# A change to a kernel

A Trainium2 kernel in raw Bass. Each change is traced through the code before it is run; then its result is given, and at the end why.

## The inputs

The reference program's inputs, by name, type and shape:

~~~text
x: float32 [6250, 256]
src: int32 [100000]
dst: int32 [100000]
edge_attr_2: float32 [100000, 2]
edge_weight: float32 [100000]
L0_gnn_W: float32 [256, 8, 32]
L0_gnn_att_src: float32 [8, 32]
L0_gnn_att_dst: float32 [8, 32]
L0_gnn_bias: float32 [256]
L1_gnn_W1: float32 [256, 512]
L1_gnn_b1: float32 [512]
L1_gnn_gamma1: float32 [512]
L1_gnn_beta1: float32 [512]
L1_gnn_W2: float32 [512, 256]
L1_gnn_b2: float32 [256]
L1_gnn_gamma2: float32 [256]
L1_gnn_beta2: float32 [256]
L2_gnn_W: float32 [256, 256]
L2_gnn_b: float32 [256]
L3_gnn_W_forward: float32 [64, 256]
L3_gnn_W_reverse: float32 [64, 256]
L3_gnn_attn_forward: float32 [1, 4, 64]
~~~

## The kernel

This version passes the check below. Parts that the changes do not touch are left out, as marked.

~~~python
from contextlib import ExitStack
import numpy as np
import concourse.bass as bass
from concourse import mybir
F32 = mybir.dt.float32
I32 = mybir.dt.int32
ALU = mybir.AluOpType
ACT = mybir.ActivationFunctionType
AXX = mybir.AxisListType.X
P = 128
NODES = 6250
EDGES = 100000
FEAT = 256
NODE_TILES = -(-NODES // P)
NODES_PAD = NODE_TILES * P
FULL_TILES = NODES // P
TAIL_ROWS = NODES - FULL_TILES * P
CHUNKS = -(-EDGES // P)
EDGES_PAD = CHUNKS * P
STEPS = CHUNKS + NODE_TILES - 1
GROUP = 16
GROUPS = -(-STEPS // GROUP)
LOT = 7
LOTS = NODE_TILES // LOT
STEPS_PAD = GROUPS * GROUP
# ... lines 26 to 31 left out
HIDDEN = 512
ROW3 = 2 * OUT3 + 2 * HEADS3
# ... lines 34 to 38 left out
SLOTS = 60
AHEAD = SLOTS - (NODE_TILES - 1)
HOTS = 12
HOTS_EARLY = 8
EDGE_BANKS = 8
# ... lines 44 to 49 stand in the diff
        self.sem, self.base, self.n, self.by = sem, base, n, by
        self.up = (sem, by)
    def __call__(self, k):
# ... lines 53 to 57 left out
class Named(Span):
    def __init__(self, sem, base, names, rounds):
        super().__init__(sem, base, len(names) * rounds, 1)
        self.names, self.given = names, 0
    def at(self, name, k=0):
# ... lines 63 to 67 left out
class Signal:
    def __init__(self, sem, by=1):
        self.sem, self.by, self.given = sem, by, 0
    def take(self, n):
        span = Span(self.sem, self.given, n, self.by)
        self.given += n * self.by
        return span
    def named(self, names, rounds=1):
        names = names.split()
        span = Named(self.sem, self.given, names, rounds)
        self.given += len(names) * rounds
        return span
def inside(i, n):
    return 0 <= i < n
def bcast(ap, axis, shape):
    return ap.unsqueeze(axis).to_broadcast(shape)
def node_rows(table, a, b):
    return table.rearrange("(t p) f -> p t f", p=P)[:, a:b, :]
def lot(view, a):
# ... lines 87 to 136 stand in the diff
        t.then_inc(*self.stat.up)
        e.wait_ge(*self.stat(i))
        for j in self.tiles(i):
            t = e.bn_aggr(self.moments[:, j % self.ring_n, :], self.stats[:, j % self.ring_n, :])
# ... lines 141 to 148 stand in the diff
        e.wait_ge(*self.root(i))
        e.reciprocal(self.rstd[:, self.ring(i)], self.rstd[:, self.ring(i)]).then_inc(*self.inverse.up)
        e.wait_ge(*self.inverse(i))
        e.scalar_tensor_tensor(out=self.off[:, self.ring(i)], in0=self.moments[:, self.ring(i), 0], scalar=-1.0,
                               in1=self.rstd[:, self.ring(i)], op0=ALU.mult, op1=ALU.mult).then_inc(*self.shift.up)
    def scale_of(self, e, i):
        e.wait_ge(*self.shift(i))
        for j in self.tiles(i):
            k = j % self.ring_n
            t = e.activation(self.view[:, j, :], self.view[:, j, :], ACT.Identity, scale=self.rstd[:, k:k + 1],
                             bias=self.off[:, k:k + 1])
        t.then_inc(*self.scaled.up)
def build(nc, io):
    ctx = ExitStack()
    with ctx:
        def sb(name, width, dt=F32, rows=P):
            return ctx.enter_context(nc.sbuf_tensor(name, [rows, width], dt))
        def signal(name, by=1):
            return Signal(ctx.enter_context(nc.semaphore(name)), by)
        def dram(name, shape, dt=F32):
# ... lines 169 to 175 stand in the diff
        reg_w = sb("reg_w", 7 * HIDDEN)
        src_idx = sb("src_idx", STEPS_PAD, I32)
        dst_loc = sb("dst_loc", STEPS_PAD)
        edge_w = sb("edge_w", STEPS_PAD)
# ... lines 180 to 184 left out
        ident = sb("ident", P)
        iota_row = sb("iota_row", P)
        adst = sb("adst", NODE_TILES * HEADS0)
        dinv = sb("dinv", NODE_TILES)
        small = sb("small", 512)
        psum = [ctx.enter_context(nc.psum_tensor(f"bank{k}", [P, 512], F32)) for k in range(8)]
        tab_h0 = dram("tab_h0", [NODES_PAD, ROW0])
        tab_x1 = dram("tab_x1", [NODES_PAD, FEAT])
        tab_h2 = dram("tab_h2", [NODES_PAD, FEAT])
        tab_x2 = dram("tab_x2", [NODES_PAD, FEAT])
        tab_h3 = dram("tab_h3", [NODES_PAD, ROW3])
# ... lines 196 to 199 left out
        x_sb = reg_x[:, 0:NODE_TILES * FEAT].rearrange("p (t f) -> p t f", f=FEAT)
        acc = reg_acc[:, :].rearrange("p (t f) -> p t f", f=ACC_W)
# ... lines 202 to 208 stand in the diff
        s_rowload = signal("rows_loaded", 16)
        s_store = signal("stores", 16)
        s_edge_rows = signal("edge_rows_loaded", 16)
        s_lot = [signal(f"x_lot{k}_loaded", 16) for k in range(LOTS)]
        s_stage = [signal(f"stage{k}_stored", 16) for k in range(2)]
# ... lines 214 to 217 left out
        s_turned, s_turned2 = signal("tile_turned"), signal("hidden_turned")
        s_kept, s_kept2 = signal("tile_kept"), signal("hidden_kept")
        s_product, s_product2 = signal("dense_product"), signal("dense_product2")
        s_taken, s_taken2 = signal("product_taken"), signal("product2_taken")
        s_row_turned, s_row_kept = signal("edge_row_turned"), signal("edge_row_kept")
        norm_a = [signal(f"norm_{n}") for n in ("stats", "moments", "root", "inverse", "shift", "scaled")]
        norm_b = [signal(f"norm2_{n}") for n in ("stats", "moments", "root", "inverse", "shift", "scaled")]
# ... lines 225 to 230 left out
        s_mean, s_bias, s_residual = signal("mean_made"), signal("bias_added"), signal("residual_added")
        s_degree, s_gamma, s_beta = signal("degree_scaled"), signal("gamma_scaled"), signal("beta_added")
        s_cleared, s_hidden = signal("sums_cleared"), signal("hidden_made")
        s_hid_in, s_hid_v = signal("hidden_root"), signal("hidden_normed")
# ... lines 235 to 287 left out
        pre_ends, pre_rows, pre_loads = s_ends.take(1), s_rowload.take(3), s_load.take(3)
        pre_store, edge_rows = s_store.take(3), s_edge_rows.take(2 * STEP_BLOCKS)
        src_kept = s_store.take(1)
        x_lots = [s_lot[a].take(2 if a == LOTS - 1 else 1) for a in range(LOTS)]
# ... lines 292 to 298 stand in the diff
            n = i - FIRST_PIECE
            if not inside(n, 4 * STEP_BLOCKS):
# ... lines 301 to 309 left out
        def load_x(e, lots, tail_clear):
            for a in range(LOTS):
                full = slice(a * LOT, min((a + 1) * LOT, FULL_TILES))
                e.dma_start(x_sb[:, full, :], x_rows[:, full, :]).then_inc(*lots[a].up)
# ... lines 314 to 457 left out
            e.tensor_copy(iota_row[:, :], small_i).then_inc(*pre_v.done("iota_row"))
# ... lines 459 to 461 left out
            e.tensor_scalar(ident[:, :], iota_row[:, :], part, None, ALU.is_equal).then_inc(*pre_v.done("ident"))
# ... lines 463 to 557 left out
        def slot_rows(e, t):
            v = e.snap(slot_regs[t % GROUP], min_val=0, max_val=(SLOTS - 1) * FEAT)
            return scratch[:, bass.DynSlice(v, FEAT)]
# ... lines 561 to 571 left out
        def cut(width, rows=P):
# ... lines 573 to 846 left out
        def heads_vector(e):
# ... lines 848 to 871 left out
            for i in range(STEPS_PAD):
# ... lines 873 to 875 left out
                e.wait_ge(*ch_a.at("weights", g))
                e.tensor_tensor(v, v, bcast(row[:, FEAT:ROW0], 2, [P, H, D]), ALU.mult).then_inc(*weighted0.up)
# ... lines 878 to 886 left out
        bias0 = reg_w[:, 0:FEAT]
        m0_v = v_order.named("x_tail degree den recip dinv")
# ... lines 889 to 895 stand in the diff
            v = lot(sums, a).rearrange("p t (h d) -> p t h d", h=n_heads)
            return e.tensor_tensor(v, v, bcast(lot(factors, a), 3, [P, LOT, n_heads, FEAT // n_heads]), ALU.mult)
        src_by_chunk = s_rowload.take(1)
        def close0_sync(e):
            heads_over(e)
            e.wait_ge(*src_kept.end)
            e.dma_start(src_idx[:, 0:CHUNKS], io["src_cols"]).then_inc(*src_by_chunk.up)
            load_x(e, x_lots0, m0_v.at("x_tail"))
            for a in range(LOTS):
                e.wait_ge(*degree0(a))
                e.dma_start(store_lot(tab_x1, a), lot(sums, a)).then_inc(*x1_stored.up)
        def close0_vector(e):
            heads_over(e)
            e.memset(x_sb[:, FULL_TILES, :], 0.0).then_inc(*m0_v.done("x_tail"))
            e.tensor_scalar(dinv[:, :], acc[:, :, FEAT + HEADS0], 1.0, None, ALU.add).then_inc(*m0_v.done("degree"))
# ... lines 911 to 951 left out
        ring_hots = scratch[:, SLOTS * FEAT:SLOTS * FEAT + HOTS * P].rearrange("p (s f) -> p s f", f=P)
        class EdgePass:
            def __init__(self, table, weighted):
                self.table, self.weighted = table, weighted
                self.got = [s_slot[k].take(len(range(k, CHUNKS, AHEAD))) for k in range(AHEAD)]
                self.product, self.added = s_edge.take(STEPS), s_added.take(STEPS)
                if weighted:
                    self.hot = s_hot.take(STEPS)
                else:
                    self.far, self.hot4 = s_far.take(STEPS), s_hot4.take(-(-STEPS // 4))
            def gpsimd(self, e):
                for j in range(CHUNKS):
                    if j >= AHEAD:
                        e.wait_ge(*self.product(j - AHEAD))
# ... lines 966 to 983 stand in the diff
                        e.wait_ge(*self.hot(i))
                    else:
# ... lines 986 to 1104 stand in the diff
        attn_row = reg_w[0:HEADS3, 8 * FEAT:8 * FEAT + OUT3]
        turner = reg_w[0:OUT3, 2112:2112 + OUT3 + HEADS3]
        w3 = reg_w[:, 2200:2200 + 2 * ROW3].rearrange("p (k f) -> p k f", k=2)
        loads2 = s_load.take(8)
# ... lines 1109 to 1119 stand in the diff
            for out, name in ((bias2, "b2"), (gamma2, "gamma2"), (beta2, "beta2"), (bias_l2, "b_l2")):
                e.dma_start(out, io[name].partition_broadcast(P)).then_inc(*loads2.up)
            e.dma_start(wl2, io["w_l2"].rearrange("(k p) f -> p k f", p=P)).then_inc(*loads2.up)
# ... lines 1123 to 1132 stand in the diff
            for d in range(2):
                for k in range(2):
                    e.matmul(psum[1 + 2 * d + k][:, 0:OUT3 + HEADS3], raw[:, d, k * P:(k + 1) * P], turner, start=True,
                             stop=True).then_inc(*w3_t.done(f"w{d}{k}"))
        def weights3_vector(e):
            e.wait_ge(*w3_t.at("attn"))
            e.tensor_copy(turner[:, OUT3:OUT3 + HEADS3], psum[0][0:OUT3, 0:HEADS3]).then_inc(*w3_v.done("attn"))
            e.tensor_copy(turner[:, 0:OUT3], ident[0:OUT3, 0:OUT3]).then_inc(*w3_v.done("turner"))
            for d in range(2):
                for k in range(2):
                    bank = psum[1 + 2 * d + k]
                    e.wait_ge(*w3_t.at(f"w{d}{k}"))
                    e.tensor_copy(w3[:, k, d * OUT3:(d + 1) * OUT3], bank[:, 0:OUT3])
                    t = e.tensor_copy(w3[:, k, 2 * OUT3 + d * HEADS3:2 * OUT3 + (d + 1) * HEADS3],
# ... lines 1147 to 1279 stand in the diff
        reverse = reg_b[:, 512:512 + 4 * OUT3].rearrange("p (s f) -> p s f", s=4)
        message = reg_b[:, 768:768 + 4 * OUT3].rearrange("p (s f) -> p s f", s=4)
        weight3 = reg_b[:, 2048:2048 + 3 * GROUP * HEADS3].rearrange("p (g t h) -> p g t h", g=3, h=HEADS3)
        part_score = reg_b[:, 2304:2304 + 2 * GROUP * HEADS3].rearrange("p (k t h) -> p k t h", k=2, h=HEADS3)
# ... lines 1284 to 1298 left out
        reversed3, mixed3 = s_reverse.take(STEPS_PAD), s_mixed.take(STEPS_PAD)
        wkept3, weighted3 = s_weights_kept.take(STEPS_PAD), s_weighted.take(STEPS_PAD)
# ... lines 1301 to 1307 stand in the diff
            e.wait_ge(*dense_l3.turned.end)
            e.wait_ge(*taken_l3.end)
# ... lines 1310 to 1343 left out
        def mix_scalar(e):
            close3_over(e)
            def weights(g):
# ... lines 1347 to 1350 left out
            def hot(i):
                if i >= 12:
                    e.wait_ge(*product3(i - 12))
                e.activation(hots3[:, i % 12, :], iota_row[:, :], ACT.Abs, scale=-1.0,
                             bias=dst_loc[:, i:i + 1]).then_inc(*far3.up)
                if i % 4 == 3:
                    four = hots3[:, (i - 3) % 12:(i - 3) % 12 + 4, :]
# ... lines 1358 to 1381 left out
        def mix_vector(e):
# ... lines 1383 to 1418 left out
                    e.tensor_copy(tops[:, g, :], top_bank[:, 256:256 + HEADS3]).then_inc(*cm_v.done("kept"))
# ... lines 1420 to 1450 left out
            for i in range(STEPS_PAD):
# ... lines 1452 to 1456 left out
                e.tensor_tensor(scaled3[:, s, 0:FEAT].rearrange("p (h d) -> p h d", h=HEADS3),
                                bcast(message[:, s, :], 1, [P, HEADS3, OUT3]),
                                bcast(weight3[:, g % 3, k, :], 2, [P, HEADS3, OUT3]),
                                ALU.mult).then_inc(*weighted3.up)
# ... lines 1461 to 1472 left out
        out_rows = io["out"][0:FULL_TILES * P, :].rearrange("(t p) f -> p t f", p=P)
        f3_v = v_order.named("picked below den den_eps recip factor")
# ... lines 1475 to 1481 stand in the diff
        def close4_vector(e):
            e.wait_ge(*added3.end)
# ... lines 1484 to 1492 left out
            e.tensor_tensor(factor, factor, bcast(tops[:, GROUPS - 1, :], 1, [P, NODE_TILES, HEADS3]),
                            ALU.subtract).then_inc(*f3_v.done("below"))
# ... lines 1495 to 1530 left out
        def close4_sync(e):
            for a in range(LOTS):
                full = slice(a * LOT, min((a + 1) * LOT, FULL_TILES))
                e.wait_ge(*norm3.scaled(a))
                e.dma_start(out_rows[:, full, :], x_sb[:, full, :]).then_inc(*out_stored.up)
            e.dma_start(io["out"][FULL_TILES * P:NODES, :],
                        x_sb[0:TAIL_ROWS, FULL_TILES, :]).then_inc(*out_stored.up)
            e.wait_ge(*out_stored.end)
        block = ctx.enter_context(nc.Block())
        @block.tensor
# ... lines 1541 to 1551 stand in the diff
        def _(e):
            prep_vector(e)
# ... lines 1554 to 1567 stand in the diff
        @block.scalar
        def _(e):
            prep_scalar(e)
# ... lines 1571 to 1580 stand in the diff
            close4_scalar(e)
        @block.gpsimd
        def _(e):
# ... lines 1584 to 1589 left out
            e.wait_ge(*h2_stored.end)
            edges2.gpsimd(e)
            close2_gpsimd(e)
            e.wait_ge(*x2_stored.end)
# ... lines 1594 to 1643 left out
~~~

## The check

Each version is built for the chip and then run in the instruction-level simulator with its race detector on. The run must end, and the outputs must be finite and agree with the reference within bounds. A version can fail by a data race, a semaphore race, a deadlock, NaN or inf, wrong values, a read of memory that it has not written, or a refusal by the build. The simulator fills memory that was never written with NaN and refuses most reads of bytes that still belong to an earlier tile.

## Change 1, to the kernel above

~~~diff
--- before.py
+++ after.py
@@ -44,6 +44,12 @@
 BANKS = 6
 LAG = 2
 ROW_OF_SLOTS = 32
+BODY = CHUNKS // GROUP * GROUP + GROUP
+FREE_AT = (CHUNKS - SLOTS) % SLOTS * FEAT
+FREE_W = (SLOTS - CHUNKS + BODY - NODE_TILES + 1) * FEAT
+TAIL_BANK = 6
+LOTS4 = [(a, min(a + 4, NODE_TILES)) for a in range(0, NODE_TILES, 4)]
+LOTS7 = [(a, a + LOT) for a in range(0, NODE_TILES, LOT)]
 NI, NF = 4, 3
 class Span:
     def __init__(self, sem, base, n, by):
@@ -87,50 +93,53 @@
     return view[:, a * LOT:(a + 1) * LOT, :]
 def store_lot(table, a):
     return node_rows(table, a * LOT, (a + 1) * LOT)
+def some(view, lot4):
+    return view[:, lot4[0]:lot4[1], :]
 class Dense:
-    def __init__(self, signals, source, k_chunks, weights, width, ring, banks, ident, psum):
+    def __init__(self, signals, source, k_chunks, weights, width, ring, turn_banks, banks, ident):
         turned, kept, product = signals
         self.turned, self.kept, self.product = (s.take(NODE_TILES) for s in (turned, kept, product))
         self.source, self.k_chunks, self.weights, self.width = source, k_chunks, weights, width
         self.ring, self.ident = ring.rearrange("p (s f) -> p s f", s=2), ident
-        self.turn_banks, self.banks = [psum[b] for b in banks[:2]], [psum[b] for b in banks[2:]]
+        self.turn_banks, self.banks = turn_banks, banks
+    def turn_bank(self, j):
+        return self.turn_banks[j % len(self.turn_banks)]
     def turn(self, e, j):
-        if j >= 2:
-            e.wait_ge(*self.kept(j - 2))
+        if j >= len(self.turn_banks):
+            e.wait_ge(*self.kept(j - len(self.turn_banks)))
         for k in range(self.k_chunks):
-            t = e.transpose(self.turn_banks[j % 2][:, k * P:(k + 1) * P], self.source(j)[:, k * P:(k + 1) * P],
+            t = e.transpose(self.turn_bank(j)[:, k * P:(k + 1) * P], self.source(j)[:, k * P:(k + 1) * P],
                             self.ident[:, :])
         t.then_inc(*self.turned.up)
     def keep(self, e, j):
         e.wait_ge(*self.turned(j))
         if j >= 2:
             e.wait_ge(*self.product(j - 2))
-        e.copy(self.ring[:, j % 2, :], self.turn_banks[j % 2][:, 0:self.k_chunks * P]).then_inc(*self.kept.up)
+        e.copy(self.ring[:, j % 2, :], self.turn_bank(j)[:, 0:self.k_chunks * P]).then_inc(*self.kept.up)
     def multiply(self, e, j, taken):
         e.wait_ge(*self.kept(j))
-        if j >= 2:
-            e.wait_ge(*taken(j - 2))
+        if j >= len(self.banks):
+            e.wait_ge(*taken(j - len(self.banks)))
         for k in range(self.k_chunks):
             t = e.matmul(self.out(j), self.ring[:, j % 2, k * P:(k + 1) * P], self.weights[:, k, :],
                          start=k == 0, stop=k == self.k_chunks - 1)
         t.then_inc(*self.product.up)
     def out(self, j):
-        return self.banks[j % 2][:, 0:self.width]
+        return self.banks[j % len(self.banks)][:, 0:self.width]
 class Norm:
-    def __init__(self, signals, size, view, at, eps):
-        self.n = NODE_TILES // size
-        self.stat, self.moment, self.root, self.inverse, self.shift, self.scaled = (s.take(self.n) for s in signals)
-        self.size, self.view, self.eps = size, view, eps
-        self.ring_n = 2 * LOT
-        n = self.ring_n
+    def __init__(self, signals, lots, ring_n, view, at, eps):
+        self.lots, self.ring_n, self.view, self.eps = lots, ring_n, view, eps
+        self.back = ring_n // (lots[0][1] - lots[0][0])
+        self.stat, self.moment, self.root, self.inverse, self.shift, self.scaled = (s.take(len(lots)) for s in signals)
+        n = ring_n
         self.stats = at[:, 0:n * 6].rearrange("p (t k) -> p t k", k=6)
         self.moments = at[:, n * 6:n * 8].rearrange("p (t k) -> p t k", k=2)
         self.rstd, self.off = at[:, n * 8:n * 9], at[:, n * 9:n * 10]
     def tiles(self, i):
-        return range(i * self.size, (i + 1) * self.size)
+        return range(*self.lots[i])
     def ring(self, i):
-        a = i * self.size % self.ring_n
-        return slice(a, a + self.size)
+        a, b = self.lots[i]
+        return slice(a % self.ring_n, a % self.ring_n + b - a)
     def moment_of(self, e, i):
         for j in self.tiles(i):
             t = e.bn_stats(self.stats[:, j % self.ring_n, :], self.view[:, j, :])
@@ -141,8 +150,8 @@
         t.then_inc(*self.moment.up)
     def root_of(self, e, i):
         e.wait_ge(*self.moment(i))
-        if i >= self.ring_n // self.size:
-            e.wait_ge(*self.scaled(i - self.ring_n // self.size))
+        if i >= self.back:
+            e.wait_ge(*self.scaled(i - self.back))
         e.activation(self.rstd[:, self.ring(i)], self.moments[:, self.ring(i), 1], ACT.Sqrt,
                      bias=self.eps).then_inc(*self.root.up)
     def inverse_of(self, e, i):
@@ -169,7 +178,8 @@
             return nc.dram_tensor(name, shape, dt, kind="Internal").ap()
         reg_x = sb("reg_x", max(NODE_TILES * FEAT, 3 * GROUP * (ROW0 + 1)))
         reg_acc = sb("reg_acc", NODE_TILES * ACC_W)
-        scratch = sb("scratch", SLOTS * FEAT + HOTS * P)
+        scratch = sb("scratch", SLOTS * FEAT + HOTS * P + 160)
+        ring16 = scratch[:, SLOTS * FEAT + HOTS * P:SLOTS * FEAT + HOTS * P + 160]
         reg_a = scratch[:, 0:3 * GROUP * ROW3]
         reg_b = scratch[:, 3 * GROUP * ROW3:3 * GROUP * ROW3 + 7488]
         cap = scratch[:, 3 * GROUP * ROW3 + 7488:3 * GROUP * ROW3 + 7488 + STEPS_PAD]
@@ -202,7 +212,7 @@
         sums = acc[:, :, 0:FEAT]
         x_rows = io["x"][0:FULL_TILES * P, :].rearrange("(t p) f -> p t f", p=P)
         eps_col = small[:, 440:441]
-        rings_a, rings_b = reg_b[:, 6700:6840], reg_b[:, 6850:6990]
+        rings_a = reg_b[:, 6700:6840]
         recip = reg_b[:, 7000:7000 + NODE_TILES * HEADS0].rearrange("p (t h) -> p t h", h=HEADS0)
         s_load = signal("loads", 16)
         s_ends = signal("ends_loaded", 16)
@@ -292,7 +302,7 @@
         stored = [s_stage[k].take(len(range(k, LOTS, 2))) for k in range(2)]
         row_turned, row_kept = s_row_turned.take(7 * STEP_BLOCKS), s_row_kept.take(7 * STEP_BLOCKS)
         dense0 = Dense((s_turned, s_kept, s_product), lambda j: x_sb[:, j, :], 2, w0, ACC_W,
-                       reg_w[:, 1056:1056 + 4 * P], (0, 1, 2, 3), ident, psum)
+                       reg_w[:, 1056:1056 + 4 * P], psum[0:2], psum[2:4], ident)
         h_taken = s_taken.take(NODE_TILES)
         FIRST_PIECE = 12
         def piece(i):
@@ -889,7 +899,7 @@
         m0_a = a_order.named("degree_root")
         x_lots0 = [s_lot[a].take(2 if a == LOTS - 1 else 1) for a in range(LOTS)]
         mean0, biased0, residual0 = s_mean.take(LOTS), s_bias.take(LOTS), s_residual.take(LOTS)
-        norm0 = Norm(norm_a, LOT, x_sb, rings_a, eps_col)
+        norm0 = Norm(norm_a, LOTS7, 14, x_sb, rings_a, eps_col)
         degree0 = s_degree.take(LOTS)
         x1_stored = s_store.take(LOTS)
         def weighted_mean(e, a, factors, n_heads):
@@ -966,18 +976,24 @@
                     e.indirect_dma_start(
                         ring_rows[:, j % SLOTS, :], None, self.table,
                         bass.IndirectOffsetOnAxis(ap=src_idx[:, j:j + 1], axis=0)).then_inc(*self.got[j % AHEAD].up)
-            def scalar(self, e):
-                for i in range(STEPS):
+            def bank(self, i):
+                return psum[TAIL_BANK + i % 2 if i >= BODY else i % EDGE_BANKS][:, 0:FEAT]
+            def tail(self, n, per):
+                return range(min(BODY + n * per, STEPS), min(BODY + (n + 1) * per, STEPS))
+            def tiles_done(self, n, per):
+                return self.added(self.tail(n, per)[-1] if self.tail(n, per) else STEPS - 1)
+            def scalar(self, e, steps):
+                for i in steps:
                     if i >= HOTS:
                         e.wait_ge(*self.product(i - HOTS))
                     e.activation(ring_hots[:, i % HOTS, :], iota_row[:, :], ACT.Abs, scale=-1.0,
                                  bias=dst_loc[:, i:i + 1]).then_inc(*self.far.up)
                     if i % 4 == 3 or i == STEPS - 1:
-                        some = ring_hots[:, i // 4 * 4 % HOTS:i % HOTS + 1, :]
+                        four = ring_hots[:, i // 4 * 4 % HOTS:i % HOTS + 1, :]
                         e.wait_ge(*self.far(i))
-                        e.activation(some, some, ACT.Relu, scale=-1.0, bias=1.0).then_inc(*self.hot4.up)
-            def tensor(self, e):
-                for i in range(STEPS):
+                        e.activation(four, four, ACT.Relu, scale=-1.0, bias=1.0).then_inc(*self.hot4.up)
+            def tensor(self, e, steps):
+                for i in steps:
                     if i % GROUP == 0:
                         load_slots(e, i)
                     if self.weighted:
@@ -986,119 +1002,121 @@
                         e.wait_ge(*self.hot4(i // 4))
                     if i < CHUNKS:
                         e.wait_ge(*self.got[i % AHEAD](i // AHEAD))
-                    if i >= EDGE_BANKS:
+                    if i >= BODY:
+                        e.wait_ge(*self.added(i - 2))
+                    elif i >= EDGE_BANKS:
                         e.wait_ge(*self.added(i - EDGE_BANKS))
-                    e.matmul(psum[i % EDGE_BANKS][:, 0:FEAT], ring_hots[:, i % HOTS, :], slot_rows(e, i),
+                    e.matmul(self.bank(i), ring_hots[:, i % HOTS, :], slot_rows(e, i),
                              start=True, stop=True).then_inc(*self.product.up)
-            def weighted_hot(self, e, i):
-                if i >= HOTS:
-                    e.wait_ge(*self.product(i - HOTS))
-                e.tensor_scalar(ring_hots[:, i % HOTS, :], iota_row[:, :], dst_loc[:, i:i + 1], edge_w[:, i:i + 1],
-                                ALU.is_equal, ALU.mult).then_inc(*self.hot.up)
-            def vector(self, e):
-                if self.weighted:
-                    for i in range(HOTS_EARLY):
-                        self.weighted_hot(e, i)
-                for i in range(STEPS):
-                    if self.weighted and i + HOTS_EARLY < STEPS:
-                        self.weighted_hot(e, i + HOTS_EARLY)
+            def weighted_hots(self, e, steps):
+                for i in steps:
+                    if i >= HOTS:
+                        e.wait_ge(*self.product(i - HOTS))
+                    e.tensor_scalar(ring_hots[:, i % HOTS, :], iota_row[:, :], dst_loc[:, i:i + 1],
+                                    edge_w[:, i:i + 1], ALU.is_equal, ALU.mult).then_inc(*self.hot.up)
+            def vector(self, e, steps):
+                for i in steps:
+                    if self.weighted:
+                        self.weighted_hots(e, range(i + HOTS_EARLY, min(i + HOTS_EARLY + 1, STEPS)))
                     if i % GROUP == 0:
                         load_tiles(e, "vector", i)
                     e.wait_ge(*self.product(i))
                     if i:
                         e.wait_ge(*self.added(i - 1))
                     v = sums_of(e, i, 0, FEAT)
-                    e.tensor_tensor(v, v, psum[i % EDGE_BANKS][:, 0:FEAT], ALU.add).then_inc(*self.added.up)
+                    e.tensor_tensor(v, v, self.bank(i), ALU.add).then_inc(*self.added.up)
         w1 = reg_w[:, 0:2 * HIDDEN].rearrange("p (k f) -> p k f", k=2)
         w2 = reg_w[:, 2 * HIDDEN:4 * HIDDEN].rearrange("p (k f) -> p k f", k=4)
         bias1, gamma1, beta1 = (reg_w[:, (4 + k) * HIDDEN:(5 + k) * HIDDEN] for k in range(3))
         loads1 = s_load.take(5)
         edges1 = EdgePass(tab_x1, False)
-        turn_ring = reg_a[:, 0:4 * P]
-        hid = reg_a[:, 1024:1024 + 4 * HIDDEN].rearrange("p (s f) -> p s f", s=4)
-        dense1 = Dense((s_turned, s_kept, s_product), lambda j: sums[:, j, :], 2, w1, HIDDEN, turn_ring, (0, 1, 2, 3),
-                       ident, psum)
-        dense2 = Dense((s_turned2, s_kept2, s_product2), lambda j: hid[:, j % 4, :], 4, w2, FEAT,
-                       reg_a[:, 3072:3072 + 8 * P], (4, 5, 6, 7), ident, psum)
-        hid_v = s_hid_v.named("hidden stats moments inverse normed gamma beta", 1)
+        free = scratch[:, FREE_AT:FREE_AT + FREE_W]
+        hid = free[:, 0:3 * HIDDEN].rearrange("p (s f) -> p s f", s=3)
+        dense1 = Dense((s_turned, s_kept, s_product), lambda j: sums[:, j, :], 2, w1, HIDDEN,
+                       free[:, 3 * HIDDEN:4 * HIDDEN], psum[0:1], psum[1:3], ident)
+        dense2 = Dense((s_turned2, s_kept2, s_product2), lambda j: hid[:, j % 3, :], 4, w2, FEAT,
+                       free[:, 4 * HIDDEN:6 * HIDDEN], psum[3:4], psum[4:6], ident)
         taken1, taken2 = s_taken.take(NODE_TILES), s_taken2.take(NODE_TILES)
         stat1, moment1, inverse1, shift1, gamma1_done, beta1_done = (
             s.take(NODE_TILES) for s in (norm_a[0], norm_a[1], norm_a[3], norm_a[4], s_gamma, s_beta))
         root1, hidden = s_hid_in.take(NODE_TILES), s_hidden.take(NODE_TILES)
-        h2_stored = s_store.take(LOTS)
-        ring1 = norm0
+        h2_stored = s_store.take(len(LOTS4))
+        stats1 = ring16[:, 0:12].rearrange("p (t k) -> p t k", k=6)
+        moments1 = ring16[:, 12:16].rearrange("p (t k) -> p t k", k=2)
+        rstd1 = ring16[:, 16:18]
+        PER1 = 2
+        SPREAD1 = -(-(STEPS - BODY) // PER1)
         def pass1_sync(e):
             e.wait_ge(*x1_stored.end)
             e.dma_start(w1, io["w1"].rearrange("(k p) f -> p k f", p=P)).then_inc(*loads1.up)
             e.dma_start(w2, io["w2"].rearrange("(k p) f -> p k f", p=P)).then_inc(*loads1.up)
             for out, name in ((bias1, "b1"), (gamma1, "gamma1"), (beta1, "beta1")):
                 e.dma_start(out, io[name].partition_broadcast(P)).then_inc(*loads1.up)
-        def pass1_over(e):
-            e.wait_ge(*edges1.added.end)
+        def close1_tensor(e):
             e.wait_ge(*loads1.end)
-        def close1_tensor(e):
-            pass1_over(e)
-            for i in range(NODE_TILES + 7):
-                if inside(i - 7, NODE_TILES):
-                    dense2.multiply(e, i - 7, taken2)
-                if inside(i - 5, NODE_TILES):
-                    e.wait_ge(*hidden(i - 5))
-                    dense2.turn(e, i - 5)
+            for i in range(NODE_TILES + 3):
+                edges1.tensor(e, edges1.tail(i, PER1))
+                if inside(i - 3, NODE_TILES):
+                    e.wait_ge(*hidden(i - 3))
+                    dense2.turn(e, i - 3)
+                if inside(i, NODE_TILES):
+                    e.wait_ge(*edges1.tiles_done(i, PER1))
+                    dense1.turn(e, i)
+                if inside(i - 1, NODE_TILES):
+                    dense1.multiply(e, i - 1, taken1)
+                if inside(i - 3, NODE_TILES):
+                    dense2.multiply(e, i - 3, taken2)
+        def close1_scalar(e):
+            e.wait_ge(*edges1.added(BODY - 1))
+            for i in range(NODE_TILES + 3):
+                if i % 2 == 0 and i < SPREAD1:
+                    edges1.scalar(e, edges1.tail(i // 2 + HOTS_EARLY // 4, 4))
+                if inside(i - 3, NODE_TILES):
+                    dense2.keep(e, i - 3)
+                if inside(i, NODE_TILES):
+                    dense1.keep(e, i)
                 if inside(i - 2, NODE_TILES):
-                    dense1.multiply(e, i - 2, taken1)
-                if inside(i, NODE_TILES):
-                    dense1.turn(e, i)
-        def close1_scalar(e):
-            pass1_over(e)
-            for i in range(NODE_TILES + 8):
-                if inside(i - 8, NODE_TILES):
-                    j = i - 8
-                    e.wait_ge(*dense2.product(j))
-                    e.mul(sums[:, j, :], dense2.out(j), dinv[:, j:j + 1]).then_inc(*taken2.up)
-                if inside(i - 6, NODE_TILES):
-                    dense2.keep(e, i - 6)
-                if inside(i - 4, NODE_TILES):
-                    h = hid[:, (i - 4) % 4, :]
-                    e.wait_ge(*beta1_done(i - 4))
+                    h = hid[:, (i - 2) % 3, :]
+                    e.wait_ge(*beta1_done(i - 2))
                     e.activation(h, h, ACT.Relu).then_inc(*hidden.up)
+                if inside(i - 1, NODE_TILES):
+                    k = (i - 1) % 2
+                    e.wait_ge(*moment1(i - 1))
+                    if i >= 3:
+                        e.wait_ge(*shift1(i - 3))
+                    e.activation(rstd1[:, k:k + 1], moments1[:, k, 1:2], ACT.Sqrt, bias=eps_col).then_inc(*root1.up)
                 if inside(i - 3, NODE_TILES):
-                    k = (i - 3) % ring1.ring_n
-                    e.wait_ge(*moment1(i - 3))
-                    e.activation(ring1.rstd[:, k:k + 1], ring1.moments[:, k, 1:2], ACT.Sqrt,
-                                 bias=eps_col).then_inc(*root1.up)
+                    e.wait_ge(*dense2.product(i - 3))
+                    e.mul(sums[:, i - 3, :], dense2.out(i - 3), dinv[:, i - 3:i - 2]).then_inc(*taken2.up)
+        def close1_vector(e):
+            e.wait_ge(*loads1.end)
+            for i in range(NODE_TILES + 2):
+                edges1.vector(e, edges1.tail(i, PER1))
                 if inside(i - 1, NODE_TILES):
-                    dense1.keep(e, i - 1)
-        def close1_vector(e):
-            pass1_over(e)
-            for i in range(3, NODE_TILES + 4):
-                if inside(i - 4, NODE_TILES):
-                    j = i - 4
-                    h, k = hid[:, j % 4, :], j % ring1.ring_n
+                    j = i - 1
+                    h, k = hid[:, j % 3, :], j % 2
+                    e.wait_ge(*dense1.product(j))
+                    if j >= 3:
+                        e.wait_ge(*dense2.turned(j - 3))
+                    e.scalar_tensor_tensor(out=h, in0=dense1.out(j), scalar=dinv[:, j:j + 1], in1=bias1, op0=ALU.mult,
+                                           op1=ALU.add).then_inc(*taken1.up)
+                    e.wait_ge(*taken1(j))
+                    e.bn_stats(stats1[:, k, :], h).then_inc(*stat1.up)
+                    e.wait_ge(*stat1(j))
+                    e.bn_aggr(moments1[:, k, :], stats1[:, k, :]).then_inc(*moment1.up)
                     e.wait_ge(*root1(j))
-                    e.reciprocal(ring1.rstd[:, k:k + 1], ring1.rstd[:, k:k + 1]).then_inc(*inverse1.up)
+                    e.reciprocal(rstd1[:, k:k + 1], rstd1[:, k:k + 1]).then_inc(*inverse1.up)
                     e.wait_ge(*inverse1(j))
-                    e.tensor_scalar(h, h, ring1.moments[:, k, 0:1], ring1.rstd[:, k:k + 1], ALU.subtract,
+                    e.tensor_scalar(h, h, moments1[:, k, 0:1], rstd1[:, k:k + 1], ALU.subtract,
                                     ALU.mult).then_inc(*shift1.up)
                     e.wait_ge(*shift1(j))
                     e.tensor_tensor(h, h, gamma1, ALU.mult).then_inc(*gamma1_done.up)
                     e.wait_ge(*gamma1_done(j))
                     e.tensor_tensor(h, h, beta1, ALU.add).then_inc(*beta1_done.up)
-                if inside(i - 3, NODE_TILES):
-                    j = i - 3
-                    h, k = hid[:, j % 4, :], j % ring1.ring_n
-                    e.wait_ge(*dense1.product(j))
-                    if j >= 4:
-                        e.wait_ge(*dense2.turned(j - 4))
-                    e.scalar_tensor_tensor(out=h, in0=dense1.out(j), scalar=dinv[:, j:j + 1], in1=bias1, op0=ALU.mult,
-                                           op1=ALU.add).then_inc(*taken1.up)
-                    e.wait_ge(*taken1(j))
-                    e.bn_stats(ring1.stats[:, k, :], h).then_inc(*stat1.up)
-                    e.wait_ge(*stat1(j))
-                    e.bn_aggr(ring1.moments[:, k, :], ring1.stats[:, k, :]).then_inc(*moment1.up)
         def close1_sync(e):
-            for a in range(LOTS):
-                e.wait_ge(*taken2(a * LOT + LOT - 1))
-                e.dma_start(store_lot(tab_h2, a), lot(sums, a)).then_inc(*h2_stored.up)
+            for n, (a, b) in enumerate(LOTS4):
+                e.wait_ge(*taken2(b - 1))
+                e.dma_start(node_rows(tab_h2, a, b), sums[:, a:b, :]).then_inc(*h2_stored.up)
         bias2, gamma2, beta2, bias_l2 = (reg_w[:, k * FEAT:(k + 1) * FEAT] for k in (0, 1, 2, 5))
         wl2 = reg_w[:, 3 * FEAT:5 * FEAT].rearrange("p (k f) -> p k f", k=2)
         raw = reg_w[0:OUT3, 6 * FEAT:8 * FEAT].rearrange("p (d f) -> p d f", d=2)
@@ -1109,11 +1127,12 @@
         edges2 = EdgePass(tab_h2, False)
         w3_t = t_order.named("attn w00 w01 w10 w11")
         w3_v = v_order.named("attn turner w3")
+        N4 = len(LOTS4)
         degree2, biased2, gamma2_done, beta2_done, residual2, cleared2 = (
-            s.take(LOTS) for s in (s_degree, s_bias, s_gamma, s_beta, s_residual, s_cleared))
-        norm_g = Norm(norm_a, LOT, sums, rings_a, eps_col)
-        norm_x = Norm(norm_b, LOT, x_sb, rings_b, eps_col)
-        x2_stored = s_store.take(LOTS)
+            s.take(N4) for s in (s_degree, s_bias, s_gamma, s_beta, s_residual, s_cleared))
+        norm_g = Norm(norm_a, LOTS4, 16, sums, ring16, eps_col)
+        norm_x = Norm(norm_b, LOTS4, 16, x_sb, free[:, 0:160], eps_col)
+        x2_stored = s_store.take(N4)
         def pass2_sync(e):
             e.wait_ge(*taken2.end)
             e.wait_ge(*beta1_done.end)
@@ -1123,10 +1142,8 @@
             e.dma_start(raw[:, 0, :], io["w_fwd"]).then_inc(*loads2.up)
             e.dma_start(raw[:, 1, :], io["w_rev"]).then_inc(*loads2.up)
             e.dma_start(attn_row, io["attn"]).then_inc(*loads2.up)
-        def pass2_over(e):
-            e.wait_ge(*edges2.added.end)
+        def weights3_tensor(e):
             e.wait_ge(*loads2.end)
-        def weights3_tensor(e):
             e.transpose(psum[0][0:OUT3, 0:HEADS3], attn_row,
                         ident[0:HEADS3, 0:HEADS3]).then_inc(*w3_t.done("attn"))
             e.wait_ge(*w3_v.at("turner"))
@@ -1147,133 +1164,138 @@
                                       bank[:, OUT3:OUT3 + HEADS3])
             t.then_inc(*w3_v.done("w3"))
         def close2_tensor(e):
-            pass2_over(e)
+            for i in range(N4):
+                edges2.tensor(e, edges2.tail(i, 4))
             weights3_tensor(e)
         def close2_scalar(e):
-            pass2_over(e)
-            for i in range(LOTS + 9):
-                if inside(i - 10, LOTS):
-                    norm_x.scale_of(e, i - 10)
-                if inside(i - 8, LOTS):
-                    norm_x.root_of(e, i - 8)
-                if inside(i - 4, LOTS):
-                    norm_g.scale_of(e, i - 4)
-                if inside(i - 3, LOTS):
-                    norm_g.root_of(e, i - 3)
-                if inside(i, LOTS):
-                    for j in range(i * LOT, (i + 1) * LOT):
+            for i in range(N4 + 4):
+                edges2.scalar(e, edges2.tail(i + HOTS_EARLY // 4, 4))
+                if inside(i - 4, N4):
+                    norm_x.scale_of(e, i - 4)
+                if inside(i - 1, N4):
+                    norm_g.root_of(e, i - 1)
+                if inside(i, N4):
+                    e.wait_ge(*edges2.tiles_done(i, 4))
+                    for j in range(*LOTS4[i]):
                         t = e.mul(sums[:, j, :], sums[:, j, :], dinv[:, j:j + 1])
                     t.then_inc(*degree2.up)
-            norm_x.scale_of(e, LOTS - 1)
+                if inside(i - 1, N4):
+                    norm_g.scale_of(e, i - 1)
+                if inside(i - 3, N4):
+                    norm_x.root_of(e, i - 3)
         def close2_vector(e):
-            pass2_over(e)
+            e.wait_ge(*loads2.end)
+            for i in range(N4 + 4):
+                if inside(i - 4, N4):
+                    norm_x.inverse_of(e, i - 4)
+                edges2.vector(e, edges2.tail(i, 4))
+                if inside(i - 1, N4):
+                    e.wait_ge(*biased2(i - 1))
+                    norm_g.moment_of(e, i - 1)
+                if inside(i - 3, N4):
+                    x = some(x_sb, LOTS4[i - 3])
+                    e.wait_ge(*beta2_done(i - 3))
+                    e.scalar_tensor_tensor(out=x, in0=some(sums, LOTS4[i - 3]), scalar=0.0, in1=x, op0=ALU.max,
+                                           op1=ALU.add).then_inc(*residual2.up)
+                if inside(i - 1, N4):
+                    norm_g.inverse_of(e, i - 1)
+                if inside(i - 3, N4):
+                    e.wait_ge(*residual2(i - 3))
+                    norm_x.moment_of(e, i - 3)
             weights3_vector(e)
-            for i in range(2, LOTS + 10):
-                if inside(i - 9, LOTS):
-                    norm_x.inverse_of(e, i - 9)
-                if inside(i - 8, LOTS):
-                    e.wait_ge(*residual2(i - 8))
-                    norm_x.moment_of(e, i - 8)
-                if inside(i - 7, LOTS):
-                    a = i - 7
-                    e.wait_ge(*beta2_done(a))
-                    e.scalar_tensor_tensor(out=lot(x_sb, a), in0=lot(sums, a), scalar=0.0, in1=lot(x_sb, a),
-                                           op0=ALU.max, op1=ALU.add).then_inc(*residual2.up)
-                if inside(i - 5, LOTS):
-                    a = i - 5
-                    e.wait_ge(*norm_g.scaled(a))
-                    e.tensor_tensor(lot(sums, a), lot(sums, a), bcast(gamma2, 1, [P, LOT, FEAT]),
-                                    ALU.mult).then_inc(*gamma2_done.up)
-                if inside(i - 3, LOTS):
-                    norm_g.inverse_of(e, i - 3)
-                if inside(i - 2, LOTS):
-                    e.wait_ge(*biased2(i - 2))
-                    norm_g.moment_of(e, i - 2)
         def close2_gpsimd(e):
-            pass2_over(e)
-            for i in range(1, LOTS + 8):
-                if inside(i - 7, LOTS):
-                    e.wait_ge(*residual2(i - 7))
-                    e.memset(lot(sums, i - 7), 0.0).then_inc(*cleared2.up)
-                if inside(i - 6, LOTS):
-                    a = i - 6
-                    e.wait_ge(*gamma2_done(a))
-                    e.tensor_tensor(lot(sums, a), lot(sums, a), bcast(beta2, 1, [P, LOT, FEAT]),
-                                    ALU.add).then_inc(*beta2_done.up)
-                if inside(i - 1, LOTS):
-                    a = i - 1
-                    e.wait_ge(*degree2(a))
-                    e.tensor_tensor(lot(sums, a), lot(sums, a), bcast(bias2, 1, [P, LOT, FEAT]),
-                                    ALU.add).then_inc(*biased2.up)
+            e.wait_ge(*loads2.end)
+            for i in range(N4 + 3):
+                if inside(i - 2, N4):
+                    v = some(sums, LOTS4[i - 2])
+                    n = LOTS4[i - 2][1] - LOTS4[i - 2][0]
+                    e.wait_ge(*norm_g.scaled(i - 2))
+                    e.tensor_tensor(v, v, bcast(gamma2, 1, [P, n, FEAT]), ALU.mult).then_inc(*gamma2_done.up)
+                    e.wait_ge(*gamma2_done(i - 2))
+                    e.tensor_tensor(v, v, bcast(beta2, 1, [P, n, FEAT]), ALU.add).then_inc(*beta2_done.up)
+                if inside(i, N4):
+                    v = some(sums, LOTS4[i])
+                    n = LOTS4[i][1] - LOTS4[i][0]
+                    e.wait_ge(*degree2(i))
+                    e.tensor_tensor(v, v, bcast(bias2, 1, [P, n, FEAT]), ALU.add).then_inc(*biased2.up)
+                if inside(i - 3, N4):
+                    e.wait_ge(*residual2(i - 3))
+                    e.memset(some(sums, LOTS4[i - 3]), 0.0).then_inc(*cleared2.up)
         def close2_sync(e):
-            for a in range(LOTS):
-                e.wait_ge(*norm_x.scaled(a))
-                e.dma_start(store_lot(tab_x2, a), lot(x_sb, a)).then_inc(*x2_stored.up)
+            for i, (a, b) in enumerate(LOTS4):
+                e.wait_ge(*norm_x.scaled(i))
+                e.dma_start(node_rows(tab_x2, a, b), x_sb[:, a:b, :]).then_inc(*x2_stored.up)
         edges3 = EdgePass(tab_x2, True)
-        dense_l2 = Dense((s_turned, s_kept, s_product), lambda j: sums[:, j, :], 2, wl2, FEAT, turn_ring, (0, 1, 2, 3),
-                         ident, psum)
-        biased_ring = reg_a[:, 1024:1024 + 2 * FEAT].rearrange("p (s f) -> p s f", s=2)
+        dense_l2 = Dense((s_turned, s_kept, s_product), lambda j: sums[:, j, :], 2, wl2, FEAT, free[:, 0:2 * FEAT],
+                         psum[0:1], psum[1:3], ident)
+        biased_ring = free[:, 2 * FEAT:4 * FEAT].rearrange("p (s f) -> p s f", s=2)
         taken_l2, residual_l2, cleared_l2 = (s.take(NODE_TILES) for s in (s_taken, s_residual, s_cleared))
-        norm_l2 = Norm(norm_a, 1, x_sb, rings_a, eps_col)
+        norm_l2 = Norm(norm_a, [(j, j + 1) for j in range(NODE_TILES)], 14, x_sb, ring16, eps_col)
         dense_l3 = Dense((s_turned2, s_kept2, s_product2), lambda j: x_sb[:, j, :], 2, w3, ROW3,
-                         reg_a[:, 2048:2048 + 4 * P], (4, 5, 6, 7), ident, psum)
-        table3 = reg_b[:, 0:NODE_TILES * ROW3].rearrange("p (t f) -> p t f", f=ROW3)
+                         free[:, 4 * FEAT:6 * FEAT], psum[3:4], psum[4:6], ident)
+        table3 = free[:, 6 * FEAT:6 * FEAT + 8 * ROW3].rearrange("p (t f) -> p t f", f=ROW3)
         taken_l3 = s_taken2.take(NODE_TILES)
-        h3_stored = s_store.take(LOTS)
+        h3_stored = [s_stage[k].take(len(LOTS4[k::2])) for k in range(2)]
+        PER3 = 2
+        src_by_step = s_rowload.take(1)
         def close3_tensor(e):
-            e.wait_ge(*edges3.added.end)
             e.wait_ge(*w3_v.at("w3"))
-            for i in range(NODE_TILES + 9):
-                if inside(i - 9, NODE_TILES):
-                    dense_l3.multiply(e, i - 9, taken_l3)
+            for i in range(NODE_TILES + 7):
+                edges3.tensor(e, edges3.tail(i, PER3))
+                if inside(i - 5, NODE_TILES):
+                    e.wait_ge(*norm_l2.scaled(i - 5))
+                    dense_l3.turn(e, i - 5)
+                if inside(i, NODE_TILES):
+                    e.wait_ge(*edges3.tiles_done(i, PER3))
+                    dense_l2.turn(e, i)
                 if inside(i - 7, NODE_TILES):
-                    e.wait_ge(*norm_l2.scaled(i - 7))
-                    dense_l3.turn(e, i - 7)
+                    dense_l3.multiply(e, i - 7, taken_l3)
+                if inside(i - 1, NODE_TILES):
+                    dense_l2.multiply(e, i - 1, taken_l2)
+        def close3_scalar(e):
+            e.wait_ge(*edges3.added(BODY - 1))
+            for i in range(NODE_TILES + 6):
+                if inside(i - 4, NODE_TILES):
+                    norm_l2.scale_of(e, i - 4)
+                if inside(i - 6, NODE_TILES):
+                    dense_l3.keep(e, i - 6)
+                if inside(i, NODE_TILES):
+                    dense_l2.keep(e, i)
                 if inside(i - 2, NODE_TILES):
-                    dense_l2.multiply(e, i - 2, taken_l2)
-                if inside(i, NODE_TILES):
-                    dense_l2.turn(e, i)
-        def close3_scalar(e):
-            e.wait_ge(*edges3.added.end)
-            for i in range(NODE_TILES + 9):
+                    norm_l2.root_of(e, i - 2)
+        def close3_vector(e):
+            e.wait_ge(*edges3.added(BODY - 1))
+            for i in range(NODE_TILES + 8):
+                edges3.vector(e, edges3.tail(i, PER3))
+                if inside(i - 3, NODE_TILES):
+                    norm_l2.inverse_of(e, i - 3)
                 if inside(i - 8, NODE_TILES):
-                    dense_l3.keep(e, i - 8)
-                if inside(i - 6, NODE_TILES):
-                    norm_l2.scale_of(e, i - 6)
-                if inside(i - 4, NODE_TILES):
-                    norm_l2.root_of(e, i - 4)
-                if inside(i - 1, NODE_TILES):
-                    dense_l2.keep(e, i - 1)
-        def close3_vector(e):
-            for i in range(3, NODE_TILES + 10):
-                if inside(i - 10, NODE_TILES):
-                    j = i - 10
+                    j = i - 8
                     e.wait_ge(*dense_l3.product(j))
-                    e.tensor_copy(table3[:, j, :], dense_l3.out(j)).then_inc(*taken_l3.up)
-                if inside(i - 5, NODE_TILES):
-                    norm_l2.inverse_of(e, i - 5)
-                if inside(i - 4, NODE_TILES):
-                    e.wait_ge(*residual_l2(i - 4))
-                    norm_l2.moment_of(e, i - 4)
-                if inside(i - 3, NODE_TILES):
-                    j = i - 3
+                    if j >= 8 and j % 4 == 0:
+                        e.wait_ge(*h3_stored[j // 4 % 2](j // 8 - 1))
+                    e.tensor_copy(table3[:, j % 8, :], dense_l3.out(j)).then_inc(*taken_l3.up)
+                if inside(i - 2, NODE_TILES):
+                    j = i - 2
                     v, x = biased_ring[:, j % 2, :], x_sb[:, j, :]
                     e.wait_ge(*dense_l2.product(j))
                     e.tensor_tensor(v, dense_l2.out(j), bias_l2, ALU.add).then_inc(*taken_l2.up)
                     e.wait_ge(*taken_l2(j))
                     e.scalar_tensor_tensor(out=x, in0=v, scalar=0.0, in1=x, op0=ALU.max,
                                            op1=ALU.add).then_inc(*residual_l2.up)
+                    e.wait_ge(*residual_l2(j))
+                    norm_l2.moment_of(e, j)
         def close3_gpsimd(e):
             for j in range(NODE_TILES):
-                e.wait_ge(*dense_l2.product(j))
+                e.wait_ge(*dense_l2.turned(j))
                 e.memset(acc[:, j, 0:FEAT + HEADS3], 0.0).then_inc(*cleared_l2.up)
-        src_by_step = s_rowload.take(1)
         def close3_sync(e):
-            e.wait_ge(*edges3.added.end)
+            e.wait_ge(*edges3.product(BODY - 1))
             e.dma_start(src_idx[:, :], src_dram).then_inc(*src_by_step.up)
-            for a in range(LOTS):
-                e.wait_ge(*taken_l3(a * LOT + LOT - 1))
-                e.dma_start(store_lot(tab_h3, a), lot(table3, a)).then_inc(*h3_stored.up)
+            for n, (a, b) in enumerate(LOTS4):
+                e.wait_ge(*taken_l3(b - 1))
+                e.dma_start(node_rows(tab_h3, a, b), table3[:, n % 2 * 4:n % 2 * 4 + b - a, :]).then_inc(
+                    *h3_stored[n % 2].up)
         G3 = [P, GROUP, HEADS3]
         WIDE3 = FEAT + HEADS3
         rows3 = reg_a[:, 0:3 * GROUP * ROW3].rearrange("p (s f) -> p s f", f=ROW3)
@@ -1301,7 +1323,8 @@
         product3, added3 = s_edge.take(STEPS_PAD), s_added.take(STEPS_PAD)
         scaled_3, denscaled3 = s_scaled.take(GROUPS - 1), s_denscaled.take(GROUPS - 1)
         def close3_over(e):
-            e.wait_ge(*h3_stored.end)
+            for k in range(2):
+                e.wait_ge(*h3_stored[k].end)
             e.wait_ge(*src_by_step.end)
             e.wait_ge(*cleared_l2.end)
             e.wait_ge(*norm_l2.scaled.end)
@@ -1475,7 +1498,7 @@
         f3_a = a_order.named("factor")
         mean3 = s_mean.take(LOTS)
         residual3_p, residual3_v = s_bias.take(LOTS // 2 + 1), s_residual.take(LOTS // 2)
-        norm3 = Norm(norm_a, LOT, x_sb, rings_a, eps_col)
+        norm3 = Norm(norm_a, LOTS7, 14, x_sb, rings_a, eps_col)
         out_stored = s_store.take(LOTS + 1)
         def residual3(e, a):
             return e.tensor_tensor(lot(x_sb, a), lot(sums, a), lot(x_sb, a), ALU.add)
@@ -1541,11 +1564,11 @@
         def _(e):
             prep_tensor(e)
             heads_tensor(e)
-            edges1.tensor(e)
+            edges1.tensor(e, range(BODY))
             close1_tensor(e)
-            edges2.tensor(e)
+            edges2.tensor(e, range(BODY))
             close2_tensor(e)
-            edges3.tensor(e)
+            edges3.tensor(e, range(BODY))
             close3_tensor(e)
             mix_tensor(e)
         @block.vector
@@ -1554,14 +1577,14 @@
             heads_vector(e)
             close0_vector(e)
             e.wait_ge(*x1_stored.end)
-            edges1.vector(e)
+            edges1.vector(e, range(BODY))
             close1_vector(e)
             e.wait_ge(*h2_stored.end)
-            edges2.vector(e)
+            edges2.vector(e, range(BODY))
             close2_vector(e)
             e.wait_ge(*cleared2.end)
-            edges3.vector(e)
-            e.wait_ge(*edges3.added.end)
+            edges3.weighted_hots(e, range(HOTS_EARLY))
+            edges3.vector(e, range(BODY))
             close3_vector(e)
             mix_vector(e)
             close4_vector(e)
@@ -1571,10 +1594,10 @@
             heads_scalar(e)
             close0_scalar(e)
             e.wait_ge(*x1_stored.end)
-            edges1.scalar(e)
+            edges1.scalar(e, range(BODY + HOTS_EARLY))
             close1_scalar(e)
             e.wait_ge(*h2_stored.end)
-            edges2.scalar(e)
+            edges2.scalar(e, range(BODY + HOTS_EARLY))
             close2_scalar(e)
             close3_scalar(e)
             mix_scalar(e)
~~~

### Trace

1. The diff in order.
- Constants: `BODY`, `FREE_AT`, `FREE_W`, `TAIL_BANK`, `LOTS4`, `LOTS7`; helper `some`.
- `Dense`: bank lists of any length, one or two turn banks.
- `Norm`: explicit lots, ring size and `back`.
- `scratch` grows by 160 columns for `ring16`; `rings_b` goes.
- `EdgePass`: `bank`, `tail`, `tiles_done`; engines take step ranges; steps from `BODY` use banks 6 and 7.
- Close 1: `hid`, two rings in `free`; statistics in `ring16`; 13 stores.
- Close 2: lots of four, `norm_x` in `free`, `weights3_*` moved to the end.
- Close 3: rings and an 8-deep `table3` in `free`; `h3_stored` on `s_stage`; memset after `turned`.
- Call sites: `range(BODY)`, `range(BODY + HOTS_EARLY)`, `weighted_hots`.

2. Constants. NODE_TILES = 49, CHUNKS = 782, STEPS = 830, AHEAD = 12, BODY = 784 (a multiple of 16, so register loads at 784, 800, 816 fall inside tails). FREE_AT = 722 % 60 = 2 slots = column 512; FREE_W = 14 × 256 = 3584, slots 2 to 15. LOTS4 has 13 lots, the last (48, 49).

3. Can a tail matmul still read slots 2 to 15? STEPS and AHEAD imply that step i uses a chunk of at least i − 48. Step 784 needs chunk 736 or later: 736 is slot 16, 781 is slot 1. Chunks 722 to 735 fill slots 2 to 15 and no later chunk lands there. The table that fills the registers is left out, but the passing gather `e.wait_ge(*self.product(j - AHEAD))` already needs this bound. Free writers: `close1_scalar` waits `edges1.added(BODY - 1)`, vector has itself waited product(783), and close 3 repeats both. Closed.

4. Is tile i complete at `tiles_done`? Tile i's last step is at most 781 + i. `tiles_done(i, 2)` gives 785 + 2i; with an empty tail it gives 829 = 781 + 48. With four per lot, 787 + 4i against 784 + 4i. Sufficient, so later adds do not touch tiles already handed on.

5. PSUM. Body steps 782 and 783 use banks 6 and 7; step 784 uses bank 6 after `self.added(i - 2)` = added(782). Dense work has banks 0 to 5: 0 turns, 1 and 2 products, 3 turns, 4 and 5 products. Bank 0 was last an edge bank at step 776; the first turn follows added(785). `turn` waits kept(j − 1), `multiply` waits taken(j − 2). At the next pass's start, steps 0 to 7 have no `added` wait, but `hot4(0)` follows `h2_stored.end`, hence taken2(48) and the vector work behind it. Closed. The Trainium skill's PSUM page warns that two engines on one bank and quadrant collide; these waits keep each bank to one engine.

6. Hot rings. Scalar's prefix writes 0 to 791, ending on `i % 4 == 3`: 198 `hot4` increments. The tail adds 792 to 827 (9) and 828, 829 (1): 208 = ceil(830/4). The last slice is 828 % 12 = 0 to 2. In close 1, even i from 0 to 22 gives n = 2 to 13, covering all. Edges3: eight early hots, then one per step, with an empty range past 830.

7. Close 1 deadlock? Iteration i. Tensor: tail, turn2(i−3), turn1(i), multiply1(i−1), multiply2(i−3). Scalar: hots, keep2(i−3), keep1(i), relu(i−2), root(i−1), mul(i−3). Vector: tail, then tile i−1.
- turn2(i−3) needs hidden(i−3), scalar i−1.
- turn1(i) needs added from vector i, whose preceding iteration needs root(i−2), scalar i−1.
- multiply1(i−1) needs kept(i−1), then vector's moment(i−1), then scalar's root, which stands after keep1(i).
- multiply2(i−3) needs keep2(i−3), earlier in scalar i.
- Scalar hots at i = 2 (796 to 799) need product(787), tensor i = 1.

No cycle. Last trips: tensor 51, vector 49 for tile 48, scalar 51.

8. Close 1 buffers. `hid` 0:1536, rings 1536:2048 and 2048:3072, under 3584. Tile j reuses `hid` slot j % 3 after `dense2.turned(j - 3)`. `rstd1` is rewritten after shift1 two tiles back; `moments1` is rewritten after root1 of that tile. `stats1` 0:12, `moments1` 12:16, `rstd1` 16:18 are disjoint and written before read. Removing `pass1_over` removes loads1 waits; tensor and vector keep theirs, and scalar reads no `reg_w`. Gathers for edges2 wait `h2_stored.end`, after every read of `free`.

9. Close 2 deadlock? Vector i: inverse_x(i−4), tail, moment_g(i−1), residual(i−3), inverse_g(i−1), moment_x(i−3). Scalar i: hots, scale_x(i−4), root_g(i−1), degree(i), scale_g(i−1), root_x(i−3). GpSimd i: gamma and beta (i−2), bias(i), memset(i−3). moment_g(i−1) needs biased2(i−1), from degree(i−1) in scalar i−1. beta2(i−3) comes from GpSimd i−1. root_g(i−1) follows scale_x(i−4), which needs the head of vector i. No cycle; 17, 17 and 16 trips reach lot 12.

10. Norm rings. n = 16 gives 96 + 32 + 16 + 16 = 160 columns, the exact width of `ring16` and `free[:, 0:160]`; starts 0, 4, 8, 12, and 48 % 16 = 0 for the last. `back` = 4, with `scaled(i - 4)` waited before `rstd` is rewritten; `off` follows that root. `norm_l2` has 140 columns and `back` 14, and starts after `x2_stored.end` and `cleared2.end`.

11. `weights3_*` at the end: vector loops need only tensor tails, so neither side waits early. Edges3's first hots follow the bank copies in vector order, and the Trainium skill's PSUM page calls the VectorE queue strict FIFO; `close3_tensor` still waits `w3`. The `loads2.end` waits remain on tensor, vector and gpsimd, the readers of those weights.

12. Close 3. Tensor i: tail, turn3(i−5), turn(i), multiply3(i−7), multiply(i−1). Scalar i: scale(i−4), keep3(i−6), keep(i), root(i−2). Vector i: tail, inverse(i−3), copy(i−8), tile i−2. turn3(i−5) needs scaled(i−5) and kept3(i−6), both scalar i−1 or i; is kept3(i−6) late? keep3(i−6) in scalar i needs turned3(i−6), tensor i−1, and stands before keep(i), so it runs. Vector's root(i−3) is scalar i−1. No cycle; 56, 55 and 57 trips suffice.

13. `table3`. The packing of `attn_row`, `turner` and `reverse`, with HEADS3 × OUT3 = 256, fits OUT3 = 64, HEADS3 = 4, ROW3 = 136: 1536 + 1088 = 2624 columns, within 3584. Tile 8 waits h3_stored[0](0), tile 12 [1](0), tile 48 [0](5), which is lot 10. A stage's next store follows that wait, so one DMA per semaphore is in flight; the Trainium skill's DMA page warns against two sharing one. Counts 7 and 6 match 13 lots.

14. Early `src_idx` reload: it waits edges3.product(783); tensor waited `got` for all 782 chunks by then, so no gather still reads indices. The memset of tile j waits `dense_l2.turned(j)`, the last reader of that sum. `close3_over` waits both store stages before `reg_a` is reused.

15. `scratch` grows 640 bytes; left-out tensors prevent a total. Uses of removed names in left-out lines cannot be checked; the printed uses are all replaced.

16. No printed line yields a fault. The riskiest access is the rings in `free` beneath live gather slots, closed by `added(BODY - 1)` and chunk ≥ 736. The forecast is a pass, with residual doubt over the unseen step table.

Verdict before the run: it passes the check (chance of passing: 82 in 100).

### Result

The version passed the check. It also gave the right result on a Trainium2 chip.

## Why change 1 passed

A near version deadlocked:

~~~text
DeadlockException: Deadlock detected!
simulate(): machine quiescent with 27 timeline(s) still parked — deadlock:
  core 0 I-116268: parked on SemWait { wait: SyncWait { sync_type: semaphore, id: 144, ant_name: Some("norm_moments"), wait_mode: sem_ge_imm, wait_value: Some(84), wait_reg: None }, receive_overhead_ns: 4 }
  core 0 I-136797: parked on SemWait { wait: SyncWait { sync_type: semaphore, id: 133, ant_name: Some("tile_turned"), wait_mode: sem_ge_imm, wait_value: Some(116), wait_reg: None }, receive_overhead_ns: 35 }
[cut]
~~~

From that version to this one:

~~~diff
--- before.py
+++ after.py
@@ -1291,5 +1291,5 @@
                 e.memset(acc[:, j, 0:FEAT + HEADS3], 0.0).then_inc(*cleared_l2.up)
         def close3_sync(e):
-            e.wait_ge(*edges3.added.end)
+            e.wait_ge(*edges3.product(BODY - 1))
             e.dma_start(src_idx[:, :], src_dram).then_inc(*src_by_step.up)
             for n, (a, b) in enumerate(LOTS4):
~~~

The place that could most easily have closed a cycle is the first wait of `close3_sync`. `table3` now holds 8 tiles, so vector's copy of tile 8, at i = 16, waits `h3_stored[0](0)`. That store is issued by sync after `e.wait_ge(*edges3.product(BODY - 1))`, which step 783 of the body meets, so that wait needs nothing from the tail.

The near version waited `edges3.added.end` there. The last add, step 829, stands in vector's tail at i = 22, behind the copy at i = 16 that needs sync's first store: vector waits for sync and sync for vector.

The message fits. `norm_moments` gave 7 + 49 + 13 = 69 before `norm_l2`, so value 84 is moment(14), which vector makes at i = 16 after the blocked copy. `tile_turned` gave 98 before, so 116 is turned(17), whose transpose needs added(819) from vector i = 17; tensor stops before it, at turn3(12), whose kept3(11) stands behind scalar's root(14). The waiters are likely scalar's `root_of` and gpsimd's memset; the cut message does not show the sync and vector pair.

The earlier wait is also safe for `src_idx`: tensor waits `got` of all 782 chunks before product(783). In the original kernel `table3` held every tile, so `added.end` was harmless. The rule, that an engine must not wait on work placed behind its own wait, comes from the code and message.

The trace in hindsight. The forecast was right. Step 14 came closest to the deciding line, reading "it waits edges3.product(783)", but tested it only for gathers still reading indices. Step 13 listed "Tile 8 waits h3_stored[0](0)", and step 12 ended "No cycle" over tensor, scalar and vector without sync. The link from vector's copy through sync's store back to the tail was therefore not closed: the waits at its two ends were set down, but not that sync's first store stands behind the reload's wait. Step 3 rested on the left-out step table and step 15 on left-out tensors; the result settles both for this check.

To carry over. When a change makes a buffer a short ring whose reuse waits on stores, while edge steps are interleaved with its filling, check that the storing queue's first wait is met by work that stands before the first reuse on the filling engine.
